# A change to a kernel

A Trainium2 kernel in raw Bass. Each change is traced through the code before it is run; then its result is given, and at the end why.

## The inputs

From the reference program:

~~~python
kernel_name = 'mk_decoder_preln_d4_seqx_r8_a0a6e4'
~~~

The reference program's inputs, by name, type and shape:

~~~text
x: float32 [16, 128, 128]
ctx_1024: float32 [16, 128, 128]
fside_SxS2_0: float32 [128, 128]
L0_attn_W_attn: float32 [128, 384]
L0_attn_W_proj: float32 [128, 128]
L0_xattn_ifgate_w: float32 [16, 384]
L0_xattn_ifgate_b: float32 [16]
L0_xattn_outnorm_w: float32 [128]
L0_ffn_w_gate: float32 [128, 8]
L0_ffn_w_noise: float32 [128, 8]
L0_ffn_Wd: float32 [8, 128, 64]
L0_ffn_bd: float32 [8, 64]
L0_ffn_Wu: float32 [8, 64, 128]
L0_ffn_bu: float32 [8, 128]
L1_attn_rotation_params: float32 [16, 8]
L1_attn_entangle_params: float32 [16, 8]
L1_xattn_ln_g: float32 [128]
L1_xattn_ln_b: float32 [128]
L1_xattn_cln_g: float32 [128]
L1_xattn_cln_b: float32 [128]
L1_xattn_Wq: float32 [128, 1024]
L1_xattn_Wkv: float32 [128, 128]
L1_xattn_Wo: float32 [1024, 128]
L1_xattn_Wff1: float32 [128, 1024]
L1_xattn_Wff2: float32 [512, 128]
L1_ffn_W1: float32 [512, 128]
L1_ffn_b1: float32 [512]
L1_ffn_W2: float32 [128, 512]
L1_ffn_b2: float32 [128]
L1_ffn_scale: float32 []
L2_attn_W_in: float32 [128, 512]
L2_attn_conv_w: float32 [256, 1, 4]
L2_attn_conv_b: float32 [256]
L2_attn_W_x: float32 [256, 96]
L2_attn_W_dt: float32 [64, 256]
L2_attn_b_dt: float32 [256]
L2_attn_A_log: float32 [256, 16]
L2_attn_D_param: float32 [256]
L2_attn_W_out: float32 [256, 128]
L2_xattn_W_q: float32 [128, 1024]
L2_xattn_W_k: float32 [128, 1024]
L2_xattn_W_v: float32 [128, 1024]
L2_xattn_W_out: float32 [1024, 128]
L2_xattn_b_out: float32 [128]
L2_ffn_w_gate: float32 [352, 128]
L2_ffn_w_up: float32 [352, 128]
L2_ffn_w_down: float32 [128, 352]
L3_attn_Wq: float32 [128, 512]
L3_attn_bq: float32 [512]
L3_attn_Wk: float32 [128, 512]
L3_attn_bk: float32 [512]
L3_attn_Wv: float32 [128, 512]
L3_attn_bv: float32 [512]
L3_attn_Wo: float32 [512, 128]
L3_attn_bo: float32 [128]
L3_attn_alpha: float32 [8, 64]
L3_attn_aug_param: float32 [1, 8, 64]
L3_attn_ln_scale: float32 [128]
L3_attn_ln_bias: float32 [128]
L3_xattn_w: float32 [1, 1, 128]
L3_xattn_u: float32 [1, 1, 128]
L3_ffn_gate_w: float32 [14, 128]
L3_ffn_w1: float32 [14, 128, 256]
L3_ffn_b1: float32 [14, 256]
L3_ffn_w2: float32 [14, 256, 128]
L3_ffn_b2: float32 [14, 128]
~~~

## The kernel

This version passes the check below. Parts that the changes do not touch are left out, as marked.

~~~python
from contextlib import ExitStack
import numpy as np
import concourse.bass as bass
from concourse import mybir
from concourse.alu_op_type import AluOpType as ALU
F32 = mybir.dt.float32
BF16 = mybir.dt.bfloat16
U32 = mybir.dt.uint32
I32 = mybir.dt.int32
ACT = mybir.ActivationFunctionType
AX = mybir.AxisListType
P = 128
NB = 16
D = 128
QUAD = 4
NQ = NB // QUAD
TOK = NB * P
QT = QUAD * P
FP4 = 16
FP4_LINKS = 8
NEG = -1.0e30
# ... lines 22 to 28 stand in the diff
    "l1_xattn": dict(ln_g=(128, 1), ln_b=(128, 1), cln_g=(128, 1), cln_b=(128, 1), wq=(128, 1024), wkk=(128, 128),
                     wv=(128, 64), wo=(128, 1024), wff1=(128, 1024), wff2=(128, 512)),
    "l1_ffn": dict(w1=(128, 512), b1=(128, 4), w2=(128, 512), b2=(128, 128), scale=(128, 1)),
    "l2_mamba": dict(w_in=(128, 512), conv_w=(128, 8), conv_b=(128, 2), w_x=(128, 256), w_bc=(128, 192), w_dt=(128, 256),
                     b_dt=(128, 2), a_log=(128, 32), d_skip=(128, 2), w_out=(128, 256)),
    "l2_xattn": dict(wq=(128, 1024), wk=(128, 1024), wv=(128, 1024), wo=(128, 1024), b_out=(1, 128), bias=(128, 128)),
    "l2_ffn": dict(wg=(128, 384), wu=(128, 384), wd=(128, 352)),
    "l3_attn": dict(wq=(128, 512), wk=(128, 512), wv=(128, 512), bq=(128, 4), bk=(128, 4), bv=(128, 4),
                    wo=(128, 512), bo=(1, 128), alpha=(128, 4), aug=(128, 4), ln_scale=(128, 128),
                    ln_bias=(128, 128), heads=(128, 32)),
    "l3_rwkv": dict(w=(128, 1), u=(128, 1)),
    "l3_moe": dict(gate=(128, 14), experts=(128, 7196), b2=(14, 128), first_row=(128, 14), jump=(128, 14),
                   over=(128, 3), turn=(128, 7)),
}
EARLY = ("l0_attn", "l0_mlstm", "l0_moe", "l1_attn", "l1_xattn", "l1_ffn")
# ... lines 44 to 54 left out
def after(eng, sem, value):
    if whole(value) and value <= 0:
        return
    eng.wait_ge(sem, value)
# ... lines 59 to 71 left out
        self.nc, self.G, self.tag, self.stack, self.sems = nc, G, tag, ExitStack(), []
# ... lines 73 to 78 left out
    def sb(self, name, shape, dt=F32):
        return self.stack.enter_context(self.nc.sbuf_tensor(f"{self.tag}_{name}", shape, dt))
# ... lines 81 to 106 left out
def row_stats(nc, s, src, eps, twice=False):
    HALF = NB // 2
# ... lines 109 to 117 left out
    def stats_of(dve, half):
# ... lines 119 to 123 left out
        both, apart, spread, apart2 = (small[:, n, bs] for n in range(4))
# ... lines 125 to 151 left out
def variances(nc, dve, own, done, G, bs, eps, twice, link=None):
    st, both, apart, spread = (G.st[:, bs], *(G.spread[:, n, bs] for n in range(3)))
# ... lines 154 to 182 left out
    def __init__(self, nc, G, s, first=NB - QUAD, twice=False, eps=1e-5):
        self.nc, self.G, self.first, self.twice, self.eps = nc, G, first, twice, eps
# ... lines 185 to 187 left out
        G.begun = self
# ... lines 189 to 212 left out
        self.nc, self.G, self.first, self.applied, self.twice, self.eps = nc, G, begun.first, begun.applied, begun.twice, begun.eps
# ... lines 214 to 235 left out
class Lead:
    def __init__(self, nc, G, s, weights, banks, gT=None, bT=None):
        self.nc, self.G, self.weights, self.banks, self.gT, self.bT = nc, G, weights, banks, gT, bT
        self.spent, G.spent = G.spent, []
        for handle in G.cleared:
            nc.release_semaphore(handle)
        G.cleared = []
        begun, G.begun = G.begun, None
# ... lines 244 to 251 left out
        nc, G = self.nc, self.G
# ... lines 253 to 258 left out
    def scalar(self, act, q):
        nc, G = self.nc, self.G
        act.wait_ge(self.turned, q + 1)
        dst, bank = G.xnT[:, q * QUAD:(q + 1) * QUAD, :], heads4(G.ps[:, self.banks[q], :])
        if self.gT is None:
            nc.scalar.copy(dst, bank).then_inc(self.stored, 1)
# ... lines 265 to 268 left out
def layernorm(nc, G, tag, weights, src=None, outT=None, eps=1e-5, gT=None, bT=None, also=None, also_act=None,
# ... lines 270 to 273 left out
        src, begun, G.begun = (lambda b: G.x[:, b, :]), G.begun, None
    first, G.started = not G.started, True
    spent, G.spent = G.spent, []
    for handle in G.cleared:
        nc.release_semaphore(handle)
    G.cleared = []
    with Scope(nc, G, f"ln_{tag}") as s:
# ... lines 281 to 349 left out
        def _(act):
# ... lines 351 to 354 left out
            for q in range(NQ):
                act.wait_ge(turned, q + 1)
                dst, bank = outT[:, q * QUAD:(q + 1) * QUAD, :], heads4(G.ps[:, q, :])
                if gT is None:
                    nc.scalar.copy(dst, bank).then_inc(stored, 1)
# ... lines 360 to 365 left out
def wide_attention(nc, G, cfg, gT=None, bT=None):
    U, DV, HALF = 2, 64, 4
# ... lines 368 to 370 left out
    VS = 2 if own else 3
    ON_ACT = HALF
    with Scope(nc, G, cfg.tag) as s:
        S_BANKS, T_BANKS, O_BANK, RING = ((0, 1), (2, 3), 4, (5, 6, 7)) if own else ((0, 1, 2, 3), (4,), 5, (6, 7))
# ... lines 375 to 377 left out
        v_sb = s.sb("v", [P, VS, 1024 if own else DV])
# ... lines 379 to 381 left out
        probsT = s.sb("probsT", [P, 2, 2, HALF, P])
# ... lines 383 to 385 left out
        oT = s.sb("oT", [P, 2, 8, P])
        (b_made, b_set, x_ready, p_made, q_set, k_set, v_set, scored, bias_added, maxed, exped, inverted, normed, turned,
         copied, summed, o_copied, out_made, added) = (s.sem(n) for n in (
# ... lines 389 to 392 left out
        engine = {name: eng for name, _, _, _, eng in cfg.proj}
# ... lines 394 to 415 left out
        def wait_taken(eng, m):
# ... lines 417 to 423 left out
            else:
                eng.wait_ge(dict(q=q_set, k=k_set, v=v_set)[name[0]], per[name[0]] * b + rank[name] + 1)
# ... lines 426 to 429 left out
        def _(pe):
# ... lines 431 to 448 left out
            def scores(D):
                b, u = D // U, D % U
                pe.wait_ge(q_set, U * b + u + 1)
                pe.wait_ge(k_set, U * b + u + 1 if own else b + 1)
# ... lines 453 to 469 left out
            def times_v(D):
                b, u = D // U, D % U
                pe.wait_ge(copied, 2 * D + 2)
                pe.wait_ge(v_set, U * b + u + 1 if own else b + 1)
# ... lines 474 to 485 left out
                mm.then_inc(summed, 1)
            def finish(b):
                pe.wait_ge(o_copied, U * (b + 1))
# ... lines 489 to 492 left out
                mm.then_inc(out_made, 1)
# ... lines 494 to 524 left out
        def take(eng, me, name, b):
# ... lines 526 to 528 left out
            copy = nc.scalar.copy if me == "A" else nc.vector.tensor_copy
# ... lines 530 to 534 left out
            if name == "kv":
                copy(k_sb[:, b % 2, 0, :], bank[:, 0:P]).then_inc(k_set, 1)
                copy(v_sb[:, b % VS, :], bank[:, P:P + DV]).then_inc(v_set, 1)
            elif name[0] == "v":
                c0 = 512 * int(name[1])
                copy(v_sb[:, b % VS, c0:c0 + 512], bank).then_inc(v_set, 1)
# ... lines 541 to 543 left out
            else:
                c0 = 4 * int(name[1])
                copy(k_sb[:, b % 2, c0:c0 + 4, :], heads4(bank)).then_inc(k_set, 1)
        @block.scalar
        def _(act):
            def take_o(D):
                b, u = D // U, D % U
                act.wait_ge(summed, D + 1)
                after(act, out_made, b - 1)
                nc.scalar.copy(oT[:, b % 2, HALF * u:HALF * u + HALF, :], heads4(G.ps[:, O_BANK, :])).then_inc(o_copied, 1)
# ... lines 554 to 564 left out
            if cfg.b_out is not None:
                act.wait_ge(b_made, 1)
                nc.scalar.copy(b_rows[:], S_of(0, 1)[:, 0:P]).then_inc(b_set, 1)
# ... lines 568 to 591 left out
        def _(dve):
            def maximum(D, n):
# ... lines 594 to 597 left out
                if cfg.bias:
                    values = biased[:, D % 2, n, :]
                    nc.vector.tensor_tensor(values, S_of(D, n), cfg.bias(D % U, n), ALU.add).then_inc(bias_added, 1)
                    dve.wait_ge(bias_added, 2 * D + n + 1)
                nc.vector.tensor_reduce(neg_max[:, D % 2, n, :], heads4(values), AX.X, ALU.max, negate=True).then_inc(maxed, 1)
            def copy(D, n):
                dve.wait_ge(turned, 2 * D + n + 1)
                after(dve, summed, D - 1)
                nc.vector.tensor_copy(probsT[:, D % 2, n, :, :], heads4(T_of(n))).then_inc(copied, 1)
# ... lines 607 to 610 left out
            def add(b):
                dve.wait_ge(out_made, b + 1)
# ... lines 613 to 658 left out
        def _(pool):
# ... lines 660 to 664 left out
            for D in range(STEPS):
# ... lines 666 to 671 left out
                if cfg.b_out is not None and D % (U * QUAD) == 1:
                    q = D // (U * QUAD)
                    x = G.x[:, q * QUAD:(q + 1) * QUAD, :]
                    nc.gpsimd.tensor_tensor(x, x, b_rows[:].unsqueeze(1).broadcast_to([P, QUAD, P]), ALU.add).then_inc(x_ready, 1)
                if ahead and D == U * ahead.first + 3:
                    ahead.scales(pool)
                if ahead and D > U * ahead.first + 3 and ahead.applied < ahead.first:
                    ahead.apply(pool, nc.gpsimd, 3)
def narrow_attention(nc, G, tag, w=None, q_scale=None, prepare=None):
    H, DH, U, VP = 16, 8, 2, 32
    SCALE = DH ** -0.5
    STEPS = NB * U
    projected = w is not None
    ON_ACT = 2
    T_LAG = 3 if projected else 2
    V_LAG = T_LAG + 1
    OUT_LAG = V_LAG + (2 if projected else 1)
    first, G.started = not G.started, True
# ... lines 690 to 696 stand in the diff
        neg_max = s.sb("neg_max", [P, 2, 8])
        row_sum = s.sb("row_sum", [P, 2, 8])
# ... lines 699 to 705 stand in the diff
             "masked", "p_made", "p_taken", "q_set", "v_set", "k_ready", "scored", "maxed", "exped", "row_summed", "row_inverted",
             "evened", "turned", "copied", "summed", "o_copied", "o_turned", "inverted", "normed", "out_made", "added",
             "consts"))
        O_BANK, X_BANK = 6, 7
        lead = Lead(nc, G, s, tag, (4, 5, O_BANK, O_BANK))
        ahead = Ahead(nc, G, s, twice=not projected)
        DONE = OUT_LAG + U * ahead.first
        Q, K, V, E = (slice(n * P, (n + 1) * P) for n in range(4))
        block = s.block()
        at = lambda t: (t // U, t % U)
        s_bank = lambda t: 2 * (t % 2)
# ... lines 717 to 722 stand in the diff
            if first:
                load_rest(nc, G, sp)
            lead.sync(sp)
        @block.tensor
        def _(pe):
            def project(b):
                lead.wait(pe, b)
                after(pe, p_taken, b)
                after(pe, added, b - 4)
                tokens = G.xnT[:, b, :]
                nc.tensor.matmul(G.ps[:, X_BANK, Q], w["wq"], tokens, start=True, stop=True)
                nc.tensor.matmul(G.ps[:, X_BANK, K], w["wk"], tokens, start=True, stop=True)
                nc.tensor.matmul(G.ps[:, X_BANK, V], tokens, w["wv"], start=True, stop=True).then_inc(p_made, 1)
            def scores(t):
                b, s_ = at(t)
                if s_ == 0:
# ... lines 739 to 741 left out
                if projected:
                    for n in range(2):
                        nc.tensor.matmul(G.ps[:, s_bank(t) + n, :], G.ident_bf[:], G.mask_qk_bf[:].unsqueeze(1).broadcast_to([P, 4, P]),
                                         start=True, stop=False, skip_group_check=True)
                for n in range(2):
                    rows = slice(64 * s_ + 32 * n, 64 * s_ + 32 * n + 32)
                    mm = nc.tensor.matmul(G.ps[:, s_bank(t) + n, :], q_sb[rows, b % 2, :], k_one[rows, b % 2, :, :],
                                          start=not projected, stop=True, skip_group_check=True)
                mm.then_inc(scored, 1)
            def turn(t):
                if projected:
                    pe.wait_ge(evened, t + 1)
                else:
                    pe.wait_ge(exped, t + 1)
                after(pe, copied, t)
                for g in range(8):
                    mm = nc.tensor.transpose(T_all[:, g * P:(g + 1) * P], probs[:, t % 4, g, :], G.c["ident"])
                mm.then_inc(turned, 1)
            def times_v(t):
                b, s_ = at(t)
                pe.wait_ge(copied, t + 1)
                if s_ == 0:
                    if projected:
# ... lines 765 to 770 stand in the diff
                    mm = nc.tensor.matmul(O_of(s_)[VP * j:VP * (j + 1), g // 4, :], v_sb[:, b % 4, h, :], probsT[:, t % 2, g, :],
# ... lines 772 to 786 stand in the diff
                    mm.then_inc(o_turned, 1)
            pe.wait_ge(G.loaded["const"], 16)
            lead.needs(pe)
            lead.tensor(pe, 0)
            if projected:
                project(0)
                pe.wait_ge(consts, 1)
                pe.wait_ge(p_taken, 1)
            lead.tensor(pe, 1)
            if not projected:
                keep_clock(nc, G, X_BANK, 10)
            for t in range(STEPS + OUT_LAG + 1):
                b, s_ = at(t)
                if t < STEPS:
                    scores(t)
                if not projected and t < OUT_LAG:
                    keep_clock(nc, G, X_BANK, 5)
                if projected and s_ == 0 and b + 1 < NB:
# ... lines 805 to 810 left out
                    turn(t - T_LAG)
                if V_LAG <= t < STEPS + V_LAG:
                    if t == V_LAG:
                        lead.wait(pe, NB - 1)
                    times_v(t - V_LAG)
                v = t - OUT_LAG
                if 0 <= v < STEPS and v % U == U - 1:
                    finish(v // U)
        @block.scalar
        def _(act):
            def take(b):
                act.wait_ge(p_made, b + 1)
                after(act, scored, U * (b - 1))
                after(act, k_ready, b - 1)
# ... lines 825 to 838 stand in the diff
                act.wait_ge(masked, 2)
                take(0)
            lead.scalar(act, 1)
            for t in range(STEPS + V_LAG + 1):
                b, s_ = at(t)
                if t < STEPS:
                    act.wait_ge(maxed, t + 1)
                    after(act, turned, t - 3)
                    if projected:
                        after(act, row_inverted, t - 1)
                    for g in range(8):
                        total = row_sum[:, t % 2, g:g + 1] if projected and g < ON_ACT else None
                        ins = nc.scalar.activation(probs[:, t % 4, g, :], S_of(t)[:, g * P:(g + 1) * P], ACT.Exp,
                                                   bias=neg_max[:, t % 2, g:g + 1], accum_out=total)
                    ins.then_inc(exped, 1)
                if projected and s_ == 0 and b + 1 < NB:
# ... lines 855 to 860 left out
        def _(dve):
# ... lines 862 to 867 left out
            def normalize(b):
                out = by_head(G.ps[:, X_BANK, :], H)
                dve.wait_ge(o_turned, b + 1)
                nc.vector.reciprocal(recip[:, b % 2, :], out[:, :, DH]).then_inc(inverted, 1)
                dve.wait_ge(inverted, b + 1)
                nc.vector.tensor_tensor(o_sb[:, b % 2, :, :], out[:, :, 0:DH], along(recip[:, b % 2, :], [P, H, DH]), ALU.mult)\
# ... lines 874 to 877 left out
            def add(b):
                dve.wait_ge(out_made, b + 1)
                nc.vector.tensor_tensor(G.x[:, b, :], G.x[:, b, :], G.ps[:, X_BANK, E], ALU.add).then_inc(added, 1)
            def seen(b):
                dve.wait_ge(added, b + 1)
                ahead.stats(b)
                if b + 1 == ahead.first:
                    ahead.variances(dve)
            lead.rest.early(dve, nc.vector, 0, 0)
            dve.wait_ge(G.loaded["const"], 16)
            if first:
                small_constants(nc, G, dve).then_inc(consts, 1)
            if prepare:
                lead.needs(dve)
# ... lines 892 to 898 stand in the diff
            lead.rest.variances(dve)
            for q in range(1, lead.rest.first // QUAD):
                lead.rest.early(dve, nc.vector, 0, q)
            lead.rest.late(dve, nc.vector, 0)
            for t in range(STEPS + OUT_LAG + 1):
                b, s_ = at(t)
                if t < STEPS:
                    dve.wait_ge(scored, t + 1)
                    after(dve, exped, t - 1)
                    nc.vector.tensor_reduce(neg_max[:, t % 2, :], by_head(S_of(t), 8), AX.X, ALU.max, negate=True).then_inc(maxed, 1)
                if projected and 1 <= t < STEPS + 1:
                    sums(t - 1)
                if T_LAG <= t < STEPS + T_LAG:
                    v = t - T_LAG
                    dve.wait_ge(turned, v + 1)
                    after(dve, summed, v - 1)
                    if projected:
                        nc.vector.tensor_tensor(probsT[:, v % 2, :, :], by_head(T_all, 8),
                                                G.c["decay"].unsqueeze(1).broadcast_to([P, 8, P]), ALU.mult).then_inc(copied, 1)
                    else:
                        nc.vector.tensor_copy(probsT[:, v % 2, :, :], by_head(T_all, 8)).then_inc(copied, 1)
                v = t - OUT_LAG
                if 0 <= v < STEPS and v % U == U - 1:
                    if projected:
                        add(v // U)
                    else:
                        normalize(v // U)
                    seen(v // U)
        @block.gpsimd
        def _(pool):
            def keys(b):
# ... lines 930 to 940 left out
                if not projected:
                    after(pool, summed, U * (b - 3))
                    nc.gpsimd.tensor_copy(v_sb[:, b % 4, :, 0:DH], by_head(G.xn[:, b, :], H)).then_inc(v_set, 1)
            lead.rest.early(pool, nc.gpsimd, 1)
            pool.wait_ge(masked, 2 if projected else 3)
# ... lines 946 to 953 left out
            for t in range(STEPS + OUT_LAG + 1):
                b, s_ = at(t)
# ... lines 956 to 966 left out
def l0_attn(nc, G):
# ... lines 968 to 977 left out
class Wkv:
    SCANS, PIECES = 4, 8
    def __init__(self, nc, G, s):
        self.nc, self.G, self.w = nc, G, G.w["l3_rwkv"]
# ... lines 982 to 996 left out
        nc, G = self.nc, self.G
# ... lines 998 to 1020 left out
        nc, G = self.nc, self.G
# ... lines 1022 to 1059 left out
    def sum(self, dve, q, n):
# ... lines 1061 to 1063 left out
        self.nc.vector.tensor_tensor(out[:], self.scans[n][:, :, 0:P], self.scans[n + 2][:, :, 2:2 + P], ALU.add).then_inc(self.summed, 1)
    def add_own_den(self, pool, q):
        quad = slice(q * QUAD, (q + 1) * QUAD)
        pool.wait_ge(self.summed, 2 * (q + 1))
# ... lines 1068 to 1089 left out
def swiglu(nc, G, w, wkv):
# ... lines 1091 to 1093 left out
    with Scope(nc, G, "swiglu") as s:
        gate = s.sb("gate", [P, 2, QT])
        hidden = s.sb("hidden", [P, 2, CH, QT])
        made, gated, multiplied, out_made, added = (s.sem(n) for n in ("made", "gated", "multiplied", "out_made", "added"))
# ... lines 1098 to 1100 left out
        def _(pe):
# ... lines 1102 to 1108 left out
            def down(q):
# ... lines 1110 to 1115 left out
                mm.then_inc(out_made, 1)
# ... lines 1117 to 1128 left out
        def _(dve):
            def add(q):
                dve.wait_ge(out_made, q + 1)
# ... lines 1132 to 1167 left out
class MambaWeights:
# ... lines 1169 to 1171 left out
        self.nc, self.G, self.w = nc, G, G.w["l2_mamba"]
# ... lines 1173 to 1184 left out
        nc, G = self.nc, self.G
# ... lines 1186 to 1188 left out
        nc, G, TAPS = self.nc, self.G, self.TAPS
# ... lines 1190 to 1194 left out
    def scalar(self, act, bank):
        nc, G = self.nc, self.G
        act.wait_ge(self.taps_turned, 1)
        nc.scalar.copy(self.taps[:], G.ps[0:2 * self.TAPS, bank, 0:P]).then_inc(self.taps_copied, 1)
        nc.scalar.activation(self.ea[:].rearrange("p a n -> p (a n)"), self.w["a_log"], ACT.Exp).then_inc(self.ea_set, 1)
    def fixed(self, dve):
        nc, G, w, NS = self.nc, self.G, self.w, self.NS
# ... lines 1202 to 1217 left out
        nc, G = self.nc, self.G
# ... lines 1219 to 1230 left out
def l1_ffn(nc, G, kept):
# ... lines 1232 to 1234 left out
    with Scope(nc, G, "l1_ffn") as s:
# ... lines 1236 to 1242 left out
        placed, biased, prepared, near_set, even_set, rows_made, rows_set, h_made, gelued, z_made, z_set, out_made, added = (
# ... lines 1244 to 1279 left out
        def _(pe):
# ... lines 1281 to 1309 left out
            def down(q):
# ... lines 1311 to 1337 left out
                mm.then_inc(out_made, 1)
# ... lines 1339 to 1355 left out
        def _(dve):
# ... lines 1357 to 1371 left out
            def add(q):
                dve.wait_ge(out_made, q + 1)
# ... lines 1374 to 1438 left out
def top_two(nc, dve, own, G, logits, top8, work, gates, n, nb=NB, link=None):
# ... lines 1440 to 1460 left out
def l0_mlstm_and_moe(nc, G):
    wm = G.w["l0_moe"]
    E, CH = 8, 4
    w = G.w["l0_mlstm"]
    H, DH, CAP, EPS = 8, 16, 15.0, 5e-5
# ... lines 1466 to 1468 left out
    with Scope(nc, G, "l0_mlstm") as s:
        bias15 = s.sb("bias15", [P, 2])
        wq, wkv = s.sb("wq", [P, 2, 160]), s.sb("wkv", [P, 2, 160])
        gain = s.sb("gain", [P, D])
        zeros = s.sb("zeros", [P, P])
# ... lines 1474 to 1491 left out
        (prepared, gates_made, gates_set, logs_set, own, own_pool, rows_set, floor_set, cols_turned,
         cols_set, spread, high_set, high_taken, split_set, q_ready, e_made, s_made, exped, multiplied, summed, o_copied,
         o_turned, o_read, squared, ms_set, rrms_set, evened, added, half_set) = (s.sem(n) for n in (
# ... lines 1495 to 1512 left out
        (n_ready, n_scaled, n_normed, n_turned, n_stored, rated, less_set, less_exped, picked_set, gates_turned, gates_stored,
         m_blank, split3, made, relued, m_multiplied, out_made, m_added, c_normed, c_turned, c_stored) = (s.sem(n) for n in (
# ... lines 1515 to 1544 left out
        E_BANK, S_BANK, O_BANK, R_BANK, G_BANK = (0, 1), (2, 3, 4, 5), 6, 7, (6, 7)
        M_BANK, Y_BANK, N_BANK, C_BANK = (0, 2), 4, 5, 7
# ... lines 1547 to 1550 left out
        def _(pe):
# ... lines 1552 to 1582 left out
            for n, row in enumerate((a_row, neg_m)):
                for q in range(NQ):
                    picked = thrice[:, q, :, :].rearrange("p n k -> p (n k)")
                    mm = nc.tensor.matmul(G.ps[0:R3, E_BANK[n], q * P:(q + 1) * P], picked, row[:], start=q == 0, stop=False,
                                          skip_group_check=True)
                mm.then_inc(spread, 1)
            for part in range(2):
                for n in range(2):
                    keep_clock(2)
                    pe.wait_ge(high_set, 2 * part + n + 1)
                    nc.tensor.matmul(G.ps[0:R3, E_BANK[n], :], minus[:, part, :], high[:, part, n, :], start=False,
                                     stop=part == 1, skip_group_check=True).then_inc(high_taken, 1)
# ... lines 1595 to 1597 left out
            def exponents(b):
# ... lines 1599 to 1603 left out
                for part in range(2):
# ... lines 1605 to 1607 left out
                    heads = G.rows3_bf[:, j * H + 4 * part:j * H + 4 * part + 4]
# ... lines 1609 to 1614 left out
            def times_v(b):
# ... lines 1616 to 1624 left out
                mm.then_inc(summed, 1)
            def turn(b):
                pe.wait_ge(o_copied, b + 1)
# ... lines 1628 to 1632 left out
                mm.then_inc(o_turned, 1)
# ... lines 1634 to 1664 left out
            def give(q):
# ... lines 1666 to 1674 left out
                mm.then_inc(out_made, 1)
# ... lines 1676 to 1708 left out
        def _(act):
# ... lines 1710 to 1717 left out
            for part in range(2):
                for n in range(2):
                    if part == 0:
                        act.wait_ge(spread, n + 1)
                    else:
                        act.wait_ge(high_taken, n + 1)
                    nc.scalar.copy(high[:, part, n, :], G.ps[0:R3, E_BANK[n], :]).then_inc(high_set, 1)
            for n, rows in enumerate((a3, m3)):
                act.wait_ge(high_taken, 2 + n + 1)
                nc.scalar.copy(rows[0:R3, :], G.ps[0:R3, E_BANK[n], :]).then_inc(split_set, 1)
# ... lines 1728 to 1733 left out
            def take_o(b):
                act.wait_ge(summed, b + 1)
                after(act, o_turned, b - 1)
                nc.scalar.copy(o_sb[:, b % 2, :, :], G.ps[:, O_BANK, 0:2 * P].rearrange("p (g t) -> p g t", g=2)).then_inc(o_copied, 1)
            def take_tokens(q):
                act.wait_ge(n_turned, q)
                nc.scalar.copy(G.xnT[:, quad(q), :], heads4(G.ps[:, N_BANK, :])).then_inc(n_stored, 1)
# ... lines 1741 to 1752 left out
            def take_gates(q):
# ... lines 1754 to 1756 left out
                nc.scalar.copy(gatesT3[0:3 * E, q % 2, :], G.ps[0:3 * E, N_BANK, :]).then_inc(gates_stored, 1)
# ... lines 1758 to 1785 left out
        def _(dve):
# ... lines 1787 to 1800 left out
            def normalize(pair):
                dve.wait_ge(o_turned, 2 * (pair + 1))
# ... lines 1803 to 1858 left out
            def add(q):
                dve.wait_ge(out_made, q + 1)
# ... lines 1861 to 1974 left out
def l2_mamba(nc, G, kept):
# ... lines 1976 to 1987 left out
    with Scope(nc, G, "l2_mamba") as s:
# ... lines 1989 to 2001 left out
        (zeroed, conv_made, xt_set, xc_set, z_made, zt_set, z_set,
         bc_raw, xd_made, xd_copied, high_set, high_taken, bc_set, dt_made, tanh_set, own, dtx0_set, dtx1_set,
         b_made, b_copied, c_made, c_copied, dA0_set, dA1_set, dBx0_set, dBx1_dve, dBx1_pool, h0_set, h1_set, hc0_set, hc1_set,
         sum0, sum1, skipped, y_set, out_made, added) = (s.sem(n) for n in (
# ... lines 2006 to 2009 left out
        B_BANK, C_BANK, DA_BANK, SUM_BANK, X_BANK = 0, 1, (2, 3), (4, 5), (6, 7)
# ... lines 2011 to 2024 left out
        def _(pe):
# ... lines 2026 to 2053 left out
            def take_high(q, n):
                pe.wait_ge(high_set, 2 * q + n + 1)
                nc.tensor.matmul(G.ps[0:3 * M, BC_BANK, :], minus[:, n, :], high[:, n, :], start=False, stop=n == 1,
                                 skip_group_check=True).then_inc(high_taken, 1)
# ... lines 2058 to 2090 left out
            def project_out(q, part):
# ... lines 2092 to 2097 left out
                mm.then_inc(out_made, 1)
# ... lines 2099 to 2161 left out
        def _(act):
# ... lines 2163 to 2170 left out
            def branch_z(q, half):
                act.wait_ge(z_made, 2 * q + 2 - half)
                after(act, y_set, 2 * (q - 1))
                nc.scalar.activation(z[:, q % 2, half, :, :], bank4(X_BANK[half]), ACT.Tanh, scale=0.5).then_inc(zt_set, 1)
            def take_high(q, n):
# ... lines 2176 to 2179 left out
                nc.scalar.copy(high[:, n, :], G.ps[0:3 * M, BC_BANK, :]).then_inc(high_set, 1)
            def take_bc(q):
                act.wait_ge(high_taken, 2 * q + 2)
                after(act, c_made, NS * (q - 1))
                nc.scalar.copy(bc3[:, q % 2, :], G.ps[0:3 * M, BC_BANK, :]).then_inc(bc_set, 1)
            def take_xd(q):
# ... lines 2186 to 2188 left out
                nc.scalar.copy(xd, G.ps[:, XD_BANK, :]).then_inc(xd_copied, 1)
# ... lines 2190 to 2199 left out
            def copy_b(t):
# ... lines 2201 to 2204 left out
                nc.scalar.copy(b_sb[:, pool_fed(t) % 2, :, :], bank4(B_BANK)).then_inc(b_copied, 1)
            def copy_c(t):
                act.wait_ge(c_made, t + 1)
                after(act, hc1_set, t - 2)
                nc.scalar.copy(c_sb[:, t % 3, :, :], bank4(C_BANK)).then_inc(c_copied, 1)
# ... lines 2210 to 2252 left out
        def _(dve):
# ... lines 2254 to 2261 left out
            def branch_z(q, half):
                dve.wait_ge(zt_set, 2 * q + 2 - half)
                part = z[:, q % 2, half, :, :]
                nc.vector.scalar_tensor_tensor(part, part, 1.0, bank4(X_BANK[half]), ALU.add, ALU.mult).then_inc(z_set, 1)
# ... lines 2266 to 2302 left out
            def add(q):
                dve.wait_ge(out_made, 2 * (q + 1))
# ... lines 2305 to 2394 left out
def l2_ffn_and_l3(nc, G):
    wf, w, we = G.w["l2_ffn"], G.w["l3_attn"], G.w["l3_moe"]
    I, IC = 352, [(0, 128), (128, 128), (256, 96)]
    H, DH, CH = 8, 64, 4
    E, EC = 14, 2
    LAST = NQ - 1
    with Scope(nc, G, "l23") as s:
# ... lines 2402 to 2424 left out
        probsT = s.sb("probsT", [P, QT], BF16)
        spread3 = s.sb("spread3", [P, QT], BF16)
        v_sb = s.sb("v", [P, 2, QT])
# ... lines 2428 to 2435 left out
        both, apart, spread, mean, ve, rs = (small[:, n, :] for n in range(6))
# ... lines 2437 to 2454 left out
        nothing = s.sb("nothing", [P, D])
# ... lines 2456 to 2478 left out
        (own, blank, dec_set, q_made, q_set, qk_set, s_made, s_copied, s_turned, shifted, exped, p_set, p_turned, p_copied,
         v_made, p_made, v_set, fed_set, aug_set, prod_set, o_set, out_made, out_copied, keep_set, var_ready, rstd, applied, added) = (s.sem(n) for n in (
# ... lines 2481 to 2490 left out
        G.stored = True
        Q_BANK, K_BANK, S_BANK, T_BANK, V_BANK, P_BANK, O_BANK = (0, 1), (2, 3), 4, 4, (0, 1), (2, 3), (4, 4, 5, 4)
        G_BANK, U_BANK, X_BANK, F_BANK, HT_BANK, N_BANK = (5, 4), (6, 7), 4, (2, 7, 7, 7), ((0, 1), (5, 6), (5, 6), (5, 6)), 0
        Y_BANK, M_BANK, B_BANK, R_BANK, H_BANK = (5, 4), 6, 7, (0, 1), (2, 3)
# ... lines 2495 to 2562 left out
        def _(pe):
# ... lines 2564 to 2609 left out
            def project(q, j):
# ... lines 2611 to 2621 left out
                if j == QUAD - 1:
                    mm.then_inc(out_made, 1)
# ... lines 2624 to 2632 left out
            def project_last():
# ... lines 2634 to 2638 left out
                mm.then_inc(out_made, 1)
# ... lines 2640 to 2655 left out
                    nc.tensor.matmul(G.ps[:, Q_BANK[c % 2], :], w["wq"][:, c * P:(c + 1) * P], G.xnT[:, quad(q), :], start=True, stop=True)
                    nc.tensor.matmul(G.ps[:, K_BANK[c % 2], :], w["wk"][:, c * P:(c + 1) * P], G.xnT[:, quad(q), :], start=True, stop=True)\
# ... lines 2658 to 2666 left out
                    nc.tensor.matmul(G.ps[:, V_BANK[c % 2], :], w["wv"][:, c * P:(c + 1) * P], G.xnT[:, quad(q), :], start=True, stop=True)\
# ... lines 2668 to 2673 left out
                    mm = nc.tensor.matmul(G.ps[0:H, S_BANK, :], w["heads"][:, c * H:(c + 1) * H], qk[:, c, :], start=c == 0,
                                          stop=c == CH - 1)
# ... lines 2676 to 2834 left out
        def _(act):
            def take_x(f):
                act.wait_ge(x_turned, f + 1)
                after(act, gu_made, QUAD * f)
                nc.scalar.copy(xqT[:], G.ps[:, X_BANK, :]).then_inc(x_copied, 1)
# ... lines 2840 to 2843 left out
            def take_hidden(f):
                for j in range(QUAD):
# ... lines 2846 to 2849 left out
                    nc.scalar.copy(hidT[0:96, j % 2, 2, :], G.ps[0:96, bank, 2 * P:3 * P]).then_inc(h_copied, 1)
            def take_attended(q):
                act.wait_ge(t_turned, q + 1)
                nc.scalar.copy(G.xnT[:, quad(q), :], heads4(G.ps[:, N_BANK, :])).then_inc(t_copied, 1)
# ... lines 2854 to 2859 left out
            def take_out(q):
                act.wait_ge(out_made, q + 1)
                after(act, added, q - 1)
                nc.scalar.copy(out[:, q % 2, :, :], heads4(G.ps[:, O_BANK[q], :])).then_inc(out_copied, 1)
# ... lines 2864 to 2870 left out
            def attend(q):
# ... lines 2872 to 2876 left out
                nc.scalar.copy(s_row[:], G.ps[0:H, S_BANK, :]).then_inc(s_copied, 1)
# ... lines 2878 to 2881 left out
                nc.scalar.activation(probs[:], probs[:], ACT.Exp, scale=DH ** -0.5).then_inc(exped, 1)
# ... lines 2883 to 2887 left out
                nc.scalar.copy(probsT[0:3 * H, :], G.ps[0:3 * H, T_BANK, :]).then_inc(p_copied, 1)
# ... lines 2889 to 2906 left out
            def take_tokens(q):
                act.wait_ge(m_turned, q + 1)
                nc.scalar.copy(G.xnT[:, quad(q), :], heads4(G.ps[:, M_BANK, :])).then_inc(m_copied, 1)
# ... lines 2910 to 2912 left out
            def take_gates(q):
                act.wait_ge(gates_turned, q + 1)
                after(act, bias_made, q)
                nc.scalar.copy(gates_one[:].rearrange("p b t -> p (b t)"), G.ps[0:E, M_BANK, :]).then_inc(gates_copied, 1)
# ... lines 2917 to 2930 left out
            nc.scalar.copy(wdT[0:96, 2, :], G.ps[0:96, 6, 2 * P:3 * P]).then_inc(w_copied, 1)
# ... lines 2932 to 2963 left out
        def _(dve):
# ... lines 2965 to 2989 left out
            def scale_up(out_, scaled, scale, done):
                nc.vector.tensor_tensor(out_, blocks(scaled), along(scale, [P, scale.shape[1], FP4]), ALU.mult).then_inc(done, 1)
# ... lines 2992 to 3061 left out
            def subtract_top(q):
                dve.wait_ge(s_turned, q + 1)
                by_head = G.ps[:, T_BANK, 0:QUAD * H].rearrange("p (b h) -> p b h", b=QUAD)
                link(nc.vector.tensor_reduce(top[:], by_head, AX.X, ALU.max))
                nc.vector.tensor_tensor(probs[:], by_head, along(top[:], [P, QUAD, H]), ALU.subtract).then_inc(shifted, 1)
# ... lines 3067 to 3075 left out
            def scan(q, c):
# ... lines 3077 to 3079 left out
                nc.vector.tensor_tensor(fed[:, slot, :], v_sb[:, slot, :], G.ps[:, P_BANK[slot], :], ALU.mult).then_inc(fed_set, 1)
# ... lines 3081 to 3161 left out
            def combine(q):
                dve.wait_ge(biased, q + 1)
                for half in range(2):
                    dve.wait_ge(fetched_set[q % 2][half], 16 * QUAD * (q // 2 + 1))
                    for k in range(2):
                        for j in (2 * half, 2 * half + 1):
                            b = q * QUAD + j
                            nc.vector.scalar_tensor_tensor(G.xn[:, b, :], fetched[q][:, k, j, :], weight[:, q, k, j:j + 1], G.xn[:, b, :],
                                                           ALU.mult, ALU.add).then_inc(summed, 1)
                        dve.wait_ge(summed, 2 * (4 * q + 2 * half + k + 1))
# ... lines 3172 to 3315 left out
        def _(pool):
# ... lines 3317 to 3376 left out
            def fetch(q):
                pool.wait_ge(results_stored, 16 * len(STORES) * (q + 1))
                if q > 1:
                    pool.wait_ge(summed, 2 * QUAD * (q - 1))
# ... lines 3381 to 3388 left out
            nc.gpsimd.memset(probsT[:], 0.0).then_inc(blank, 1)
# ... lines 3390 to 3498 left out
def program(nc, aps, out, sublayers=None):
    stack = ExitStack()
    with stack:
        G = State()
        def sb(name, shape, dt=F32):
            return stack.enter_context(nc.sbuf_tensor(name, shape, dt))
        G.x = sb("x", [P, NB, D])
        G.xn = sb("xn", [P, NB, D])
        G.xnT = sb("xnT", [P, NB, P])
        G.ctxT = sb("ctxT", [P, NB, P])
        G.ctx1_flat = sb("ctx1", [P, NB * 8 * 17 + 16])
        G.ctx1 = G.ctx1_flat[:, 0:NB * 8 * 17].rearrange("p (b k) -> p b k", b=NB)
        G.odd_at = G.ctx1_flat[:, 0:TOK]
        G.wkv = sb("wkv", [P, NB, P])
        G.wkv_rows = G.ctxT
        G.aps, G.out = aps, out
        G.st = sb("st", [P, NB, 2, 3])
        G.spread = sb("spread", [P, 3, NB])
        G.mean, G.rs, G.rs2, G.var, G.neg_half = (sb(name, [P, NB]) for name in ("mean", "rs", "rs2", "var", "neg_half"))
        G.ones = sb("ones", [P, 512])
        G.ident_bf = sb("ident_bf", [P, P], BF16)
        G.rows3_bf = sb("rows3_bf", [P, 32], BF16)
        G.mask_qk_bf = sb("mask_qk_bf", [P, P], BF16)
        G.mask_kq_bf = sb("mask_kq_bf", [P, P], BF16)
# ... lines 3523 to 3536 left out
        G.c = G.w["const"]
        G.c["ones_row"] = G.ones[0:1, 0:P]
        G.ps = stack.enter_context(nc.psum_tensor("ps", [P, 8, 512], F32))
        with nc.Block() as first:
            G.first = first
            load(nc, G, aps, (sublayers or SUBLAYERS)[0] is l0_attn)
# ... lines 3543 to 3546 left out
def constants():
    t = np.arange(P)
    n_values = 256 - 16 + 1
    values = 1.0 - np.power(np.linspace(0.0, 1.0, n_values, dtype=np.float32), np.float32(1.0 / np.e))
    values = np.concatenate([np.ones(15, np.float32), values.astype(np.float32)])
    back = t[:, None] - t[None, :]
    decay = np.where(back >= 0, values[np.clip(back, 0, P - 1)], 0.0)
    later = np.where(back >= 0, 0.0, NEG)
    heads = np.repeat(np.eye(16), 8, axis=0)
    heads16 = np.repeat(np.eye(8), 16, axis=0) / 4.0
    sel_e = np.tile(np.repeat(np.eye(8), 64, axis=1), (3, 1))
    row = t % 32
    diag = row[:, None] == np.arange(4)
    fours = (t[:, None] % 4 == np.arange(32) % 4) & (np.arange(32) < 16)
    own = (t[:, None] // 32 * 4 + row[:, None] // 4 == np.arange(16)) & (row[:, None] < 16)
    quarter = t[:, None] // 4 == np.arange(32)
    return dict(ident=np.eye(P), mask_qk=later, mask_kq=later.T, decay=decay.T, heads=heads, heads16=heads16, sel_e=sel_e,
                low=np.concatenate([diag, fours, own, quarter], axis=1), rows3=np.tile(np.eye(32), (4, 1)) * (np.arange(P)[:, None] < 96), pair16=np.tile(np.repeat(np.eye(2), 16, axis=0), (4, 1)) / 4.0)
def by_rows(w, rows=P):
    n = w.shape[0] // rows
    return w.reshape(n, rows, -1).transpose(1, 0, 2).reshape(rows, -1)
def by_feature(v, rows=P):
    return v.reshape(-1, rows).T
def heads_of_64(w):
# ... lines 3571 to 3586 stand in the diff
    L["l0_moe"] = dict(wg=a["L0_ffn_w_gate"], wd=a["L0_ffn_Wd"].transpose(1, 0, 2).reshape(D, 512),
                       bd=by_feature(a["L0_ffn_bd"]), wu=by_rows(a["L0_ffn_Wu"].reshape(512, D)), bu=np.tile(a["L0_ffn_bu"], (3, 1)))
    L["l1_attn"] = dict(rot=a["L1_attn_rotation_params"].reshape(D, 1), ent=a["L1_attn_entangle_params"].reshape(D, 1))
    wkv = a["L1_xattn_Wkv"]
    L["l1_xattn"] = dict(ln_g=by_feature(a["L1_xattn_ln_g"]), ln_b=by_feature(a["L1_xattn_ln_b"]),
                         cln_g=by_feature(a["L1_xattn_cln_g"]), cln_b=by_feature(a["L1_xattn_cln_b"]),
                         wq=heads_of_64(a["L1_xattn_Wq"]), wkk=np.tile(wkv[:, :64], (1, 2)), wv=wkv[:, 64:],
                         wo=rows_of_64(a["L1_xattn_Wo"]), wff1=a["L1_xattn_Wff1"], wff2=by_rows(a["L1_xattn_Wff2"]))
    L["l1_ffn"] = dict(w1=a["L1_ffn_W1"].T, b1=by_feature(a["L1_ffn_b1"]), w2=by_rows(a["L1_ffn_W2"].T),
                       b2=np.broadcast_to(a["L1_ffn_b2"], (P, D)), scale=np.broadcast_to(a["L1_ffn_scale"], (P, 1)))
    L["l2_mamba"] = dict(w_in=a["L2_attn_W_in"], conv_w=by_rows(a["L2_attn_conv_w"].reshape(2 * P, 4)),
                         conv_b=by_feature(a["L2_attn_conv_b"]), w_x=by_rows(bc_first(a["L2_attn_W_x"])),
                         w_bc=by_rows(np.tile(a["L2_attn_W_x"][:, 64:], (1, 3))),
                         w_dt=np.concatenate([np.zeros_like(a["L2_attn_W_dt"]), a["L2_attn_W_dt"]]),
                         b_dt=by_feature(a["L2_attn_b_dt"]), a_log=by_rows(a["L2_attn_A_log"]),
                         d_skip=by_feature(a["L2_attn_D_param"]), w_out=by_rows(a["L2_attn_W_out"]))
    L["l2_xattn"] = dict(wq=heads_of_64(a["L2_xattn_W_q"]), wk=heads_of_64(a["L2_xattn_W_k"]), wv=a["L2_xattn_W_v"],
                         wo=rows_of_64(a["L2_xattn_W_out"]), b_out=a["L2_xattn_b_out"][None, :], bias=a["fside_SxS2_0"])
    rows352 = lambda m: by_rows(np.concatenate([m, np.zeros((384 - 352, D), m.dtype)]))
    L["l2_ffn"] = dict(wg=rows352(a["L2_ffn_w_gate"]), wu=rows352(a["L2_ffn_w_up"]), wd=a["L2_ffn_w_down"])
    heads = np.zeros((P, 4, 8))
    for c in range(4):
        heads[np.arange(P), c, 2 * c + np.arange(P) // 64] = 1.0
    b = lambda n: by_feature(a["L3_attn_" + n].reshape(-1))
    L["l3_attn"] = dict(wq=a["L3_attn_Wq"], wk=a["L3_attn_Wk"], wv=a["L3_attn_Wv"], bq=b("bq"), bk=b("bk"), bv=b("bv"),
                        wo=by_rows(a["L3_attn_Wo"]), bo=a["L3_attn_bo"][None, :], alpha=b("alpha"), aug=b("aug_param"),
                        ln_scale=np.broadcast_to(a["L3_attn_ln_scale"], (P, D)),
                        ln_bias=np.broadcast_to(a["L3_attn_ln_bias"], (P, D)), heads=heads.reshape(P, 32))
    L["l3_rwkv"] = dict(w=a["L3_xattn_w"].reshape(P, 1), u=a["L3_xattn_u"].reshape(P, 1))
# ... lines 3616 to 3648 left out
~~~

## The check

Each version is built for the chip and then run in the instruction-level simulator with its race detector on. The run must end, and the outputs must be finite and agree with the reference within bounds. A version can fail by a data race, a semaphore race, a deadlock, NaN or inf, wrong values, a read of memory that it has not written, or a refusal by the build. The simulator fills memory that was never written with NaN and refuses most reads of bytes that still belong to an earlier tile.

## Change 1, to the kernel above

~~~diff
--- before.py
+++ after.py
@@ -22,7 +22,7 @@
 LAYOUT = {
     "const": dict(ident=(128, 128), mask_qk=(128, 128), mask_kq=(128, 128), decay=(128, 128),
                   heads=(128, 16), heads16=(128, 8), sel_e=(24, 512), low=(128, 84), rows3=(128, 32), pair16=(128, 2)),
-    "l0_attn": dict(wq=(128, 128), wk=(128, 128), wv=(128, 128), wo=(128, 512)),
+    "l0_attn": dict(wq=(128, 128), wk=(128, 128), wv=(128, 128), wo=(128, 128)),
     "l0_mlstm": dict(wg=(128, 48), bias=(128, 2), gain=(128, 128)),
     "l0_moe": dict(wg=(128, 8), wd=(128, 512), bd=(128, 4), wu=(128, 512), bu=(24, 128)),
     "l1_attn": dict(rot=(128, 1), ent=(128, 1)),
@@ -690,7 +690,8 @@
     with Scope(nc, G, tag) as s:
         q_sb = s.sb("q", [P, 2, P])
         k_sb = s.sb("k", [P, 2, P]) if projected else None
-        v_sb = s.sb("v", [P, 4, H, VP])
+        v_sb = s.sb("v", [P, 4, 4, 4 * (VP + DH)] if projected else [P, 4, H, VP])
+        v_heads = v_sb[:].rearrange("p b j (i d) -> p b j i d", i=4)[:, :, :, :, 0:DH] if projected else None
         k_one = s.sb("k_one", [P, 2, 4, P])
         probs = s.sb("probs", [P, 4, 8, P])
         probsT = s.sb("probsT", [P, 2, 8, P])
@@ -699,7 +700,7 @@
         row_recip = s.sb("row_recip", [P, 2, 8])
         recip = s.sb("recip", [P, 2, H])
         o_sb = s.sb("o", [P, 2, H, DH])
-        oT = s.sb("oT", [P, 2, 4, P])
+        oT = s.sb("oT", [P, 2, P] if projected else [P, 2, 4, P])
         mask4 = s.sb("mask4", [P, 4])
         (masked, p_made, p_taken, q_set, v_set, k_ready, scored, maxed, exped, row_summed, row_inverted, evened, turned, copied, summed,
          o_copied, o_turned, inverted, normed, out_made, added, consts) = (s.sem(n) for n in (
@@ -717,6 +718,7 @@
         S_of = lambda t: G.ps[:, s_bank(t):s_bank(t) + 2, :].rearrange("p b n -> p (b n)")
         T_all = G.ps[:, 4:6, :].rearrange("p b n -> p (b n)")
         O_of = lambda s_: G.ps[:, O_BANK, 2 * s_ * P:2 * (s_ + 1) * P].rearrange("p (i q) -> p i q", i=2)
+        o_packed = G.ps[:, O_BANK, 0:P]
         by_head = lambda a, h: a.rearrange("p (h k) -> p h k", h=h)
         @block.sync
         def _(sp):
@@ -765,6 +767,14 @@
                         pe.wait_ge(p_taken, b + 1)
                     else:
                         pe.wait_ge(v_set, b + 1)
+                if projected:
+                    after(pe, o_copied, b)
+                    for g in range(8):
+                        i, j = 2 * s_ + g // 4, g % 4
+                        mm = nc.tensor.matmul(o_packed[VP * j:VP * (j + 1), :], v_sb[:, b % 4, j, VP * i:VP * (i + 1)],
+                                              probsT[:, t % 2, g, :], start=i == 0, stop=i == 3, skip_group_check=True)
+                    mm.then_inc(summed, 1)
+                    return
                 after(pe, o_copied, t)
                 for g in range(8):
                     h, j = 8 * s_ + g, g % 4
@@ -772,15 +782,14 @@
                                           start=True, stop=True, skip_group_check=True)
                 mm.then_inc(summed, 1)
             def finish(b):
-                pe.wait_ge(o_copied, U * (b + 1))
                 if projected:
+                    pe.wait_ge(o_copied, b + 1)
                     pe.wait_ge(p_taken, min(b + 5, NB))
                     after(pe, added, b)
-                    for i in range(4):
-                        mm = nc.tensor.matmul(G.ps[:, X_BANK, E], oT[:, b % 2, i, :], w["wo"][:, i * P:(i + 1) * P],
-                                              start=i == 0, stop=i == 3, skip_group_check=True)
-                    mm.then_inc(out_made, 1)
+                    nc.tensor.matmul(G.ps[:, X_BANK, E], oT[:, b % 2, :], w["wo"], start=True, stop=True,
+                                     skip_group_check=True).then_inc(out_made, 1)
                 else:
+                    pe.wait_ge(o_copied, U * (b + 1))
                     after(pe, normed, b)
                     for i in range(4):
                         mm = nc.tensor.transpose(G.ps[:, X_BANK, i * P:(i + 1) * P], oT[:, b % 2, i, :], G.c["ident"])
@@ -825,14 +834,18 @@
                 nc.scalar.copy(k_sb[:, b % 2, :], G.ps[:, X_BANK, K])
                 nc.scalar.activation(q_sb[:, b % 2, :], G.ps[:, X_BANK, Q], ACT.Copy, scale=SCALE).then_inc(q_set, 1)
                 after(act, summed, U * (b - 3))
-                nc.scalar.copy(v_sb[:, b % 4, :, 0:DH], by_head(G.ps[:, X_BANK, V], H)).then_inc(p_taken, 1)
+                heads = G.ps[:, X_BANK, V].rearrange("p (i j d) -> p j i d", i=4, j=4)
+                nc.scalar.copy(v_heads[:, b % 4], heads).then_inc(p_taken, 1)
             def take_o(t):
                 b, s_ = at(t)
+                if projected:
+                    if s_ == U - 1:
+                        act.wait_ge(summed, t + 1)
+                        after(act, out_made, b - 1)
+                        nc.scalar.copy(oT[:, b % 2, :], o_packed).then_inc(o_copied, 1)
+                    return
                 act.wait_ge(summed, t + 1)
-                if projected:
-                    after(act, out_made, b - 1)
-                else:
-                    after(act, o_turned, b - 1)
+                after(act, o_turned, b - 1)
                 nc.scalar.copy(oT[:, b % 2, 2 * s_:2 * s_ + 2, :], O_of(s_)).then_inc(o_copied, 1)
             lead.scalar(act, 0)
             if projected:
@@ -892,7 +905,10 @@
                 prepare(dve)
             heads = G.c["heads"].rearrange("p (r i) -> p i r", r=4)
             nc.vector.tensor_reduce(mask4[:], heads, AX.X, ALU.max).then_inc(masked, 1)
-            nc.vector.memset(v_sb[:, :, :, DH:VP], 0.0).then_inc(masked, 1)
+            if projected:
+                nc.vector.memset(v_sb[:], 0.0).then_inc(masked, 1)
+            else:
+                nc.vector.memset(v_sb[:, :, :, DH:VP], 0.0).then_inc(masked, 1)
             if not projected:
                 dve.wait_ge(masked, 2)
                 nc.vector.memset(v_sb[:, :, :, DH:DH + 1], 1.0).then_inc(masked, 1)
@@ -3571,16 +3587,14 @@
     return w.reshape(-1, 2, 2, 4, 64).transpose(0, 1, 3, 2, 4).reshape(-1, 1024)
 def rows_of_64(w):
     return by_rows(w.reshape(2, 2, 4, 64, -1).transpose(0, 2, 1, 3, 4).reshape(1024, -1))
-def rows_in_quadrants(w):
-    spread = np.zeros((4, 4, 32, w.shape[1]))
-    spread[:, :, :8] = w.reshape(4, 4, 8, -1)
-    return by_rows(spread.reshape(512, -1))
+def heads_by_residue(w):
+    return w.reshape(4, 4, 8, -1).transpose(1, 0, 2, 3).reshape(128, -1)
 def bc_first(w):
     return np.concatenate([w[:, 64:], np.zeros_like(w[:, 64:]), w[:, :64]], axis=1)
 def laid_out(a):
     wa = a["L0_attn_W_attn"]
     L = {"const": constants()}
-    L["l0_attn"] = dict(wq=wa[:, :128], wk=wa[:, 128:256], wv=wa[:, 256:], wo=rows_in_quadrants(a["L0_attn_W_proj"]))
+    L["l0_attn"] = dict(wq=wa[:, :128], wk=wa[:, 128:256], wv=wa[:, 256:], wo=heads_by_residue(a["L0_attn_W_proj"]))
     gates = a["L0_xattn_ifgate_w"]
     L["l0_mlstm"] = dict(wg=by_rows(gates.T), bias=np.tile(a["L0_xattn_ifgate_b"].reshape(2, 8), (1, NB)).T,
                          gain=np.broadcast_to(a["L0_xattn_outnorm_w"], (P, D)))
~~~

### Trace

1. The hunks, in order.
- `LAYOUT["l0_attn"]["wo"]` shrinks from 512 to 128 columns.
- `v_sb` becomes `[P, 4, 4, 160]` when projected, with a strided view `v_heads`; the other path keeps `[P, 4, 16, 32]`.
- `oT` becomes `[P, 2, P]` when projected.
- `o_packed` names bank 6, columns 0:128.
- `times_v` gains a projected branch: 8 matmuls per step, accumulating over both steps of a block, with semaphores `o_copied` and `summed`.
- `finish` waits `o_copied` at `b + 1` and issues one matmul into bank 7, `E`.
- `take` writes v through `v_heads`. `take_o` copies once per block.
- The DVE memset covers all of `v_sb` when projected.
- `heads_by_residue` replaces `rows_in_quadrants`.

2. Geometry of `v_sb`. The rearrange splits 160 columns into 4 pieces of `VP + DH` = 40 and keeps 0:8, so piece i holds columns 40i to 40i+7: 0-7, 40-47, 80-87, 120-127. The stationary read is `VP * i:VP * (i + 1)`: 0-31, 32-63, 64-95, 96-127. Does a window catch another head's data? Window 1 holds only 40-47, window 2 only 80-87, window 3 only 120-127. Relative to each window the data sits at 8i. Output partition 32j + 8i + d therefore receives piece i, and windows of the other i add zeros there. The last read column is 127, below 160.

3. Which head is that? `take` reads `"p (i j d) -> p j i d"` with i=4, j=4, so d=8 and the source column is 32i + 8j + d: head 4i + j. Source and destination are both `[P, 4, 4, 8]`. In `times_v`, `i, j = 2 * s_ + g // 4, g % 4`. For s_=0, g=5: i=1, j=1, head 5 = 8·0+5. For s_=1, g=6: i=3, j=2, head 14 = 8+6. `probsT[:, t % 2, g, :]` is the old line's moving operand, so probabilities and values match.

4. Weights. `w.reshape(4, 4, 8, -1).transpose(1, 0, 2, 3)` puts head 4i+j, feature d at row 32j + 8i + d, the same order as step 2. The shape is 128 by 128, equal to the new layout entry. `oT[:, b % 2, :]` is stationary (features by tokens) and `w["wo"]` moving, giving tokens by 128 outputs. The one K=128 matmul sums all sixteen heads. The only printed use of `rows_in_quadrants` is the replaced one; whether a left-out line names it or relies on the old width cannot be seen.

5. PSUM accumulation in bank 6. Could one group's start clear another's partial sum? The Trainium skill's PSUM page says a start clears bits over the whole bank, but only in the quadrants written. Group j writes partitions 32j to 32j+31, exactly one quadrant. Block 0, t=0: g=0..3 have i=0, start true, one per quadrant; g=4..7 have i=1, no start, and add. t=1: g=0..3 have i=2 and g=4..7 have i=3, which add. Starts happen once per quadrant per block, before every add there.

6. Between t=0 and t=1 PE also runs `scores` (banks 0-3) and `turn` (banks 4, 5). Neither writes bank 6. `lead` uses `O_BANK` for its last quads, but its stores are awaited by `lead.wait(pe, NB - 1)` at `t == V_LAG`, before the first `times_v`. `keep_clock` is not issued when projected, and uses `X_BANK`. The partial sum survives.

7. `o_copied` counts. One increment per block now. Block 0: `after(pe, o_copied, 0)` emits nothing. `times_v(2)` waits 1, satisfied by the copy of block 0. At t=3 the same value applies. Middle block 7: t=14 and 15 wait 7. Last block 15: waits 15; `finish(15)` waits 16, and t=31 supplies it. Old t=14 waited 14 single copies, all earlier ones, so the same point of progress is required and no new cycle arises. The old wait at odd t required the even copy; that copy no longer exists.

8. Does ACT read bank 6 while PE writes it? `take_o` acts only for `s_ == U - 1` and waits `summed` at t+1, carried by the last of 16 matmuls. The skill's TensorE page says MATMULs complete in program order, so all earlier ones, including the even step's, are finished. The next write to the bank waits for the copy's `o_copied`. No collision.

9. `oT` reuse. For block 2 ACT overwrites slot 0 after `after(act, out_made, 1)`, so `finish(0)` has read it. For block 15 it waits 14, meaning `finish(13)` is done, same slot 1. `finish(b)` reads after `o_copied >= b + 1`. The copy fills all 128 partitions.

10. The `summed` wait dropped at even t on ACT: does another ACT access lean on it? The v slot overwrite has its own `after(act, summed, U * (b - 3))`: block 4 waits 2, both steps of block 0. The exp output has `turned` at t-3. `probsT` reuse is guarded on DVE by `after(dve, summed, v - 1)`. PE's dropped odd wait protected only the old O half. `scores` has its own guard in lines 739-741, which are left out.

11. Memset against data. The full `nc.vector.memset(v_sb[:], 0.0)` now overlaps ACT's written columns. It is the second `masked` increment, and ACT executes `act.wait_ge(masked, 2)` before `take(0)`. `masked` counts two on this path, the reduce then the memset. For the two to be met, both must finish. PE reads v after `pe.wait_ge(p_taken, b + 1)`, whose ACT increment follows that wait. Every read column is zeroed or written.

12. Could zeros be lost in later trips? `v_heads[:, b % 4]` touches only the 8-wide pieces at the same places, so padding stays zero for all four slots.

13. Bank 7. `finish` still waits `p_taken` at min(b+5, 16) and `added` at b. Its start clears bits only; Q, K and V were each single start/stop groups already complete, so no sum breaks. DVE's `add` waits `out_made` b+1, still one increment per block.

14. Operand legality. The ACT copy reads PSUM and writes fp32 SBUF with three free dims, steps 160/40/1 against 8/32/1. Partition steps stay in dim 0. Matmul output starts at partition 32j, the column-tile positions the skill names, with 128 fp32 columns in one bank. The partial index `v_heads[:, b % 4]` is numpy-like. The skill's four-dimension operand layout is compatible with partition plus three.

15. Space. `v_sb` grows 2048 B, `oT` falls 3072 B: a net reduction.

16. Non-projected path. `v_sb`, `oT`, the memsets and the waits reduce to the former ones; `o_turned` in `take_o` and `U * (b + 1)` in `finish` remain. `v_heads` is None and is used only in `take`, which only projection calls in the printed lines.

17. Weighing. No fault was found in values, counts or order. The riskiest access is the accumulation into `o_packed` across two steps; it closes on `start=i == 0` with each j in its own quadrant, and on `after(pe, o_copied, b)`. The remaining doubt is in the four-dimensional ACT copy and the left-out lines that use `wo`'s width. The forecast is a pass.

Verdict before the run: it passes the check (chance of passing: 88 in 100).

### Result

The version passed the check. It also gave the right result on a Trainium2 chip.

## Why change 1 passed

A near version failed with a data race:

~~~text
PsumBankConflict: PSUM bank conflict (core 0): PE WRITE(ps) and the earlier Activation READ(ps) both use PSUM bank 6, partitions 0-31, and nothing orders them: the earlier instruction is Activation instruction #65 and engine PE is only synchronized with Activation instructions through #56.
Prior Instruction I-1242 : ACT TensorCopy wait:S[l0_attn_summed]>=2 out=[dt.float32@l0_attn_oT_set:[[256, 128], [1, 128]]] in=[dt.float32@ps_set+3072:[[4096, 128], [1, 128]]]  update:S[l0_attn_o_copied]++1
[cut]
~~~

From that version to this one:

~~~diff
--- before.py
+++ after.py
@@ -719,5 +719,5 @@
         T_all = G.ps[:, 4:6, :].rearrange("p b n -> p (b n)")
         O_of = lambda s_: G.ps[:, O_BANK, 2 * s_ * P:2 * (s_ + 1) * P].rearrange("p (i q) -> p i q", i=2)
-        O_packed = lambda b: G.ps[:, O_BANK, b % 2 * P:(b % 2 + 1) * P]
+        o_packed = G.ps[:, O_BANK, 0:P]
         by_head = lambda a, h: a.rearrange("p (h k) -> p h k", h=h)
         @block.sync
@@ -769,8 +769,8 @@
                         pe.wait_ge(v_set, b + 1)
                 if projected:
-                    after(pe, o_copied, b - 1)
+                    after(pe, o_copied, b)
                     for g in range(8):
                         i, j = 2 * s_ + g // 4, g % 4
-                        mm = nc.tensor.matmul(O_packed(b)[VP * j:VP * (j + 1), :], v_sb[:, b % 4, j, VP * i:VP * (i + 1)],
+                        mm = nc.tensor.matmul(o_packed[VP * j:VP * (j + 1), :], v_sb[:, b % 4, j, VP * i:VP * (i + 1)],
                                               probsT[:, t % 2, g, :], start=i == 0, stop=i == 3, skip_group_check=True)
                     mm.then_inc(summed, 1)
@@ -843,5 +843,5 @@
                         act.wait_ge(summed, t + 1)
                         after(act, out_made, b - 1)
-                        nc.scalar.copy(oT[:, b % 2, :], O_packed(b)).then_inc(o_copied, 1)
+                        nc.scalar.copy(oT[:, b % 2, :], o_packed).then_inc(o_copied, 1)
                     return
                 act.wait_ge(summed, t + 1)
~~~

The sharpest risk is PSUM bank 6. The sixteen heads of a block are gathered in `o_packed` over two steps, and ACT then copies the block out of the same bank. PE guards both steps with `after(pe, o_copied, b)`, so block 1 (t=2 and 3) waits for 1, the copy of block 0. ACT in turn copies only at `s_ == U - 1` after `act.wait_ge(summed, t + 1)`, when all 16 matmuls of the block are done.

The near version alternated column halves and waited `after(pe, o_copied, b - 1)`. For block 1 that value is 0, so `after` emits no wait. The message names ACT's copy with `summed>=2` (block 0), reading `ps_set+3072`, which is 6 × 512, against a PE write on partitions 0-31. The PE instruction is not named; likely it is the j=0 matmul at t=2. Disjoint columns do not help: the Trainium skill's PSUM page makes bank × quadrant the unit of collision, and the message reports the bank conflict.

The sum itself holds because each j fills its own 32-partition quadrant, and `start=i == 0` occurs once per quadrant per block, before that quadrant's adds.

The trace in hindsight. Steps 7 and 8 decided it: the `o_copied` count and the lack of a read beside a write in bank 6. Step 5 closed the accumulation.

Step 10 is false where it says "PE's dropped odd wait protected only the old O half". At t=3 the old wait required 3 copies, the last being that of step 2 from half 0, while PE wrote half 1, whose last copy was at t=1. The wait kept PE out of bank 6 during the other half's copy. No such copy exists at odd t now.

Steps 6 and 10 rested partly on left-out lines, for `lead` and the guard of `scores`. The passes in the simulator and on the chip settle the doubts over the four-dimensional ACT copy and the users of `wo`'s width for this run.

To carry over. When a PSUM accumulator is repacked and its semaphore counts blocks instead of steps, check that the writer waits for the latest copy out of the same bank and quadrant, even where the columns differ.
